# A change to a kernel

A Trainium2 kernel in Tile for eight cores. Each change is traced through the code before it is run; then its result is given, and at the end why.

## The inputs

From the reference program:

~~~python
kernel_name = 'mk_decoder_postln_d1_seqx_r8_f3acb7'
~~~

The reference program's inputs, by name, type and shape, before any split over the cores:

~~~text
x: bfloat16 [4, 256, 256]
ctx_1024: bfloat16 [4, 256, 128]
L0_attn_Wq: bfloat16 [256, 256]
L0_attn_Wk: bfloat16 [256, 256]
L0_attn_Wv: bfloat16 [256, 256]
L0_attn_Wo: bfloat16 [256, 256]
L0_attn_lambda_q1: bfloat16 [8]
L0_attn_lambda_k1: bfloat16 [8]
L0_attn_lambda_q2: bfloat16 [8]
L0_attn_lambda_k2: bfloat16 [8]
L0_attn_subln_weight: bfloat16 [16]
L0_xattn_Wq: bfloat16 [128, 128]
L0_xattn_bq: bfloat16 [128]
L0_xattn_Wk: bfloat16 [128, 128]
L0_xattn_bk: bfloat16 [128]
L0_ffn_w_gate: bfloat16 [1024, 256]
L0_ffn_w_up: bfloat16 [1024, 256]
L0_ffn_w_down: bfloat16 [256, 1024]
~~~

## The kernel

This version passes the check below.

~~~python
import math
import concourse.bass as bass
import concourse.tile as tile
from concourse import mybir
from concourse.libnrt import get_dma_mask_from_physical, logical_to_physical_core_id, PhysicalAddress
F32 = mybir.dt.float32
BF = mybir.dt.bfloat16
I32 = mybir.dt.int32
ALU = mybir.AluOpType
ACTF = mybir.ActivationFunctionType
AX = mybir.AxisListType
ENG = mybir.EngineType
LAMBDA_INIT = 0.8 - 0.6 * math.exp(-0.3 * 12)
EPS = 1e-5
NEG = -30000.0
BIG = 3.4028234e38
GROUP = [list(range(8))]
ARRIVE = [(0, 1, 1), (2, 1, 1), (1, 1, 1), (3, 1, 1)]
def input_shard_spec():
    return {
        "x": (("core_a", "core_b"), None, None),
        "ctx_1024": (("core_a", "core_b"), None, None),
        "L0_ffn_w_gate": (("core_a", "core_b", "hbm"), None),
        "L0_ffn_w_up": (("core_a", "core_b", "hbm"), None),
        "L0_ffn_w_down": (None, ("core_a", "core_b", "hbm")),
    }
def kernel(tc, ins, outs):
    nc = tc.nc
    out = outs[0]
    with (
        tc.tile_pool(name="const", bufs=1) as cp,
        tc.tile_pool(name="work", bufs=1) as wp,
        tc.tile_pool(name="small", bufs=2) as sp,
        tc.tile_pool(name="ps_sc", bufs=2, space=bass.MemoryType.PSUM) as ps_sc,
        tc.tile_pool(name="ps_av", bufs=1, space=bass.MemoryType.PSUM) as ps_av,
        tc.tile_pool(name="ps_ms", bufs=2, space=bass.MemoryType.PSUM) as ps_ms,
        tc.manual_schedule(engines={ENG.PE, ENG.DVE, ENG.Activation, ENG.Pool, ENG.SP}),
    ):
        body(tc, nc, ins, out, cp, wp, sp, ps_sc, ps_av, ps_ms)
def body(tc, nc, ins, out, cp, wp, sp, ps_sc, ps_av, ps_ms):
    V, S, G, PE, SY = nc.vector, nc.scalar, nc.gpsimd, nc.tensor, nc.sync
    def rows(a):
        return a.rearrange("(c p) d -> p c d", p=128)
    def ms(shape, dt=F32):
        return ps_ms.tile(shape, dt, tag="ms", name="ms")
    def sc(shape=(128, 2, 512), dt=F32):
        return ps_sc.tile(list(shape), dt, tag="sc", name="sc")
    PW = ps_av.tile([128, 512], F32, tag="pw", name="pw")
    P0 = ps_av.tile([128, 512], F32, tag="p0", name="p0")
    xin = cp.tile([128, 2, 256], BF, name="xin")
    wk = cp.tile([128, 2, 256], BF, name="wk")
    wq = cp.tile([128, 2, 256], BF, name="wq")
    wv = cp.tile([128, 2, 256], BF, name="wv")
    wo = cp.tile([128, 2, 256], BF, name="wo")
    ctx = cp.tile([128, 2, 128], BF, name="ctx")
    xw = cp.tile([128, 2, 128], BF, name="xw")
    bqk = cp.tile([128, 2], BF, name="bqk")
    b32 = cp.tile([128, 2], F32, name="b32")
    ffl = cp.tile([128, 3, 256], BF, name="ffl")
    lamv = cp.tile([128, 4, 8], BF, name="lamv")
    gcol = cp.tile([128, 1], BF, name="gcol")
    SY.dma_start(out=xin[:], in_=rows(ins["x"][0]))
    S.dma_start(out=wq[:], in_=rows(ins["L0_attn_Wq"][:, :]))
    S.preload_act_table_set("natural_log_exp_and_others")
    for j, n in enumerate(["lambda_q1", "lambda_k1", "lambda_q2", "lambda_k2"]):
        S.dma_start(out=lamv[:, j, :], in_=bass.AP(tensor=ins[f"L0_attn_{n}"], offset=0, ap=[[0, 128], [1, 8]]))
    SY.dma_start(out=wk[:], in_=rows(ins["L0_attn_Wk"][:, :]))
    SY.dma_start(out=wv[:], in_=rows(ins["L0_attn_Wv"][:, :]))
    SY.dma_start(out=ctx[:], in_=rows(ins["ctx_1024"][0]))
    SY.dma_start(out=xw[:, 0, :], in_=ins["L0_xattn_Wq"][:, :])
    SY.dma_start(out=xw[:, 1, :], in_=ins["L0_xattn_Wk"][:, :])
    SY.dma_start(out=bqk[:, 0:1], in_=ins["L0_xattn_bq"][:].unsqueeze(1))
    SY.dma_start(out=bqk[:, 1:2], in_=ins["L0_xattn_bk"][:].unsqueeze(1))
    SY.dma_start(out=ffl[:, 0, :], in_=ins["L0_ffn_w_gate"][:, :])
    SY.dma_start(out=ffl[:, 1, :], in_=ins["L0_ffn_w_up"][:, :])
    SY.dma_start(out=ffl[:, 2, :].rearrange("p (c h) -> p c h", c=2), in_=rows(ins["L0_ffn_w_down"][:, :]))
    SY.dma_start(out=wo[:], in_=rows(ins["L0_attn_Wo"][:, :]))
    SY.dma_start(out=gcol[:], in_=bass.AP(tensor=ins["L0_attn_subln_weight"], offset=0, ap=[[0, 8], [1, 16], [1, 1]]))
    wz = cp.tile([128, 384], BF, name="wz")
    I2 = cp.tile([128, 130], BF, name="I2")
    TR = cp.tile([128, 130], BF, name="TR")
    S_own = cp.tile([128, 64], BF, name="S_own")
    nmk = cp.tile([128, 64], BF, name="nmk")
    msk = cp.tile([128, 64], BF, name="msk")
    dm = cp.tile([128, 4], F32, name="dm")
    CM = cp.tile([128, 2, 256], BF, name="CM")
    ON = cp.tile([128, 128], BF, name="ON")
    one_c = cp.tile([128, 1], BF, name="one_c")
    V.memset(one_c[:], 1.0)
    ip = cp.tile([128, 4], I32, name="ip")
    ik = cp.tile([128, 4], I32, name="ik")
    E0 = [wp.tile([128, 16, 128], BF, name=f"E0_{c}") for c in range(2)]
    E1 = wp.tile([128, 32, 128], BF, name="E1")
    va = wp.tile([128, 2, 16, 17], BF, name="va")
    eps_h = cp.tile([128, 1], F32, name="eps_h")
    eps_2 = cp.tile([128, 1], F32, name="eps_2")
    eps_3 = cp.tile([128, 1], F32, name="eps_3")
    V.memset(wz[:], 0.0)
    V.memset(CM[:], -1.0 / 256.0)
    V.memset(eps_h[:], 16.0 * EPS)
    V.memset(eps_2[:], EPS * EPS)
    V.memset(eps_3[:], EPS)
    pid = G.partition_id()
    par = pid % 2
    G.iota(ip[:], pattern=[[0, 4]], base=0, channel_multiplier=1)
    G.iota(ik[:], pattern=[[1, 4]], base=0, channel_multiplier=0)
    G.memset(I2[:], 1.0)
    G.affine_select(out=I2[:], in_=I2[:], pattern=[[1, 130]], compare_op=ALU.is_equal, fill=0.0, base=0, channel_multiplier=-1)
    G.tensor_copy(out=S_own[:], in_=I2[:, bass.ds(par, 64, step=2)])
    G.memset(TR[:], 0.0)
    G.affine_select(out=TR[:], in_=TR[:], pattern=[[1, 130]], compare_op=ALU.is_ge, fill=NEG, base=0, channel_multiplier=-1)
    G.tensor_copy(out=nmk[:], in_=TR[:, bass.ds(par, 64, step=2)])
    G.tensor_scalar(out=msk[:], in0=nmk[:], scalar1=0.0, scalar2=None, op0=ALU.is_equal)
    G.memset(va[:, :, :, 16:17], 1.0)
    V.memset(E1[:, 0:16, 0:64], 0.0)
    V.memset(E1[:, 16:32, 0:64], 0.0)
    V.memset(ON[:], 1.0 / 256.0)
    for c in range(2):
        V.tensor_tensor(out=CM[:, c, c * 128:(c + 1) * 128], in0=CM[:, c, c * 128:(c + 1) * 128], in1=I2[:, 0:128], op=ALU.add)
    ident = I2[:, 0:128]
    V.tensor_scalar(out=ip[:], in0=ip[:], scalar1=3, scalar2=3, op0=ALU.arith_shift_right, op1=ALU.bitwise_and)
    V.tensor_tensor(out=dm[:], in0=ip[:], in1=ik[:], op=ALU.is_equal)
    V.tensor_scalar(out=dm[:], in0=dm[:], scalar1=8 ** -0.5, scalar2=None, op0=ALU.mult)
    def warm(n, bank, first=False):
        for _ in range(n):
            PE.matmul(bank[:, 288:512], lhsT=wz[:, 0:128], rhs=wz[:, 128:352], start=first, stop=True, skip_group_check=True)
    xT = wp.tile([128, 2, 256], BF, name="xT")
    xoT = wp.tile([128, 2, 128], BF, name="xoT")
    wT = {n: wp.tile([128, 2, 256], BF, name=f"w{n}T") for n in "qkvo"}
    kT = wp.tile([128, 2, 256], BF, name="kT")
    qx = wp.tile([128, 2, 4, 128], BF, name="qx")
    warm(10, PW, True)
    p = sc((128, 2, 256), BF)
    for c in range(2):
        for d in range(2):
            PE.transpose(p[:, d, c * 128:(c + 1) * 128], xin[:, c, d * 128:(d + 1) * 128], ident)
    V.tensor_copy(out=xT[:], in_=p[:])
    p = ms([128, 2, 128])
    for d in range(2):
        for c in range(2):
            PE.matmul(p[:, d, c * 64:(c + 1) * 64], lhsT=xin[:, c, d * 128:(d + 1) * 128], rhs=S_own[:], start=True, stop=True)
    S.copy(out=xoT[:], in_=p[:])
    def wtr(n, src, e, ps, copy):
        for d in range(2):
            PE.transpose(ps[:, d, :], src[:, e, d * 128:(d + 1) * 128], ident)
        copy(out=wT[n][:, :, e * 128:(e + 1) * 128], in_=ps[:])
    def qproj(e, p):
        for d in range(2):
            PE.matmul(p, lhsT=wT["q"][:, d, e * 128:(e + 1) * 128], rhs=xoT[:, d, :], start=d == 0, stop=d == 1)
        V.tensor_tensor(
            out=qx[:, e, :, :],
            in0=p.unsqueeze(1).broadcast_to([128, 4, 128]),
            in1=dm[:].unsqueeze(2).broadcast_to([128, 4, 128]),
            op=ALU.mult,
        )
    def kproj(e, p, copy):
        for d in range(2):
            PE.matmul(p, lhsT=wT["k"][:, d, e * 128:(e + 1) * 128], rhs=xT[:, d, :], start=d == 0, stop=d == 1)
        copy(out=kT[:, e, :], in_=p)
    wtr("q", wq, 0, ms([128, 2, 128], BF), V.tensor_copy)
    wtr("k", wk, 0, sc((128, 2, 128), BF), S.copy)
    wtr("q", wq, 1, ms([128, 2, 128], BF), V.tensor_copy)
    qproj(0, P0[:, 0:128])
    kproj(0, PW[:, 0:256], S.copy)
    lp = cp.tile([128, 2, 8], F32, name="lp")
    ls = cp.tile([128, 2], F32, name="ls")
    V.tensor_tensor(out=lp[:], in0=lamv[:, 0::2, :], in1=lamv[:, 1::2, :], op=ALU.mult)
    wtr("k", wk, 1, ms([128, 2, 128], BF), V.tensor_copy)
    pav = [t[:, 0:272].rearrange("p (u j) -> p u j", j=17) for t in (P0, PW)]
    def bias(p, n):
        for b in range(2):
            PE.matmul(
                p[:, b, 0:n].rearrange("p (k t) -> p k t", k=4)[:, :, 0:64],
                lhsT=ident, rhs=nmk[:].unsqueeze(1).broadcast_to([128, 4, 64]), start=False, stop=True, skip_group_check=True)
    def scores0(c, h, mask):
        p = sc()
        for b in range(2):
            r = 32 * (2 * h + b)
            PE.matmul(p[:, b, :], lhsT=kT[r:r + 32, c, 0:128], rhs=qx[r:r + 32, c, :, :], start=True, stop=mask != "pe", skip_group_check=True)
        if mask == "pe":
            bias(p, 512)
        S.activation(out=E0[c][:, 8 * h:8 * h + 8, :], in_=p[:].rearrange("p g (k t) -> p (g k) t", k=4), func=ACTF.Exp)
    def mask0(c, h, eng):
        md = E0[c][:, 8 * h:8 * h + 8, 0:64]
        eng.tensor_tensor(out=md, in0=md, in1=msk[:].unsqueeze(1).broadcast_to([128, 8, 64]), op=ALU.mult)
    def scores1(h):
        p = sc()
        for c in range(2):
            for b in range(2):
                r = 32 * (2 * h + b)
                PE.matmul(
                    p[:, b, 256 * c:256 * c + 256], lhsT=kT[r:r + 32, c, 128:256], rhs=qx[r:r + 32, c, :, 64:128],
                    start=c == 0, stop=True, skip_group_check=True)
        bias(p, 256)
        S.activation(out=E1[:, 16 * h:16 * h + 16, 64:128], in_=p[:].rearrange("p b (k t) -> p (b k) t", k=8), func=ACTF.Exp)
    def mask1(h, c, eng):
        for b in range(2):
            u = 16 * h + 8 * b + 4 * c
            md = E1[:, u:u + 4, 64:128]
            eng.tensor_tensor(out=md, in0=md, in1=msk[:].unsqueeze(1).broadcast_to([128, 4, 64]), op=ALU.mult)
    def av(c, h):
        for s in range(2):
            for u in range(8 * h, 8 * h + 8):
                E = E0[c][:, u, :] if s == 0 else E1[:, 8 * (u // 4) + 4 * c + u % 4, :]
                PE.matmul(
                    pav[c][:, u, :], lhsT=E, rhs=va[:, s, 8 * c + u // 2, :],
                    start=(s == 0 and u == 0), stop=s == 1, skip_group_check=True)
    ob = wp.tile([128, 16, 16], BF, name="ob")
    onT = wp.tile([128, 2, 128], BF, name="onT")
    dd = wp.tile([128, 16, 16], BF, name="dd")
    hm = wp.tile([128, 16], F32, name="hm")
    nlam = cp.tile([128, 1], F32, name="nlam")
    rden = wp.tile([128, 32], F32, name="rden")
    yb = [wp.tile([128, nb, 2, 256], BF, name=f"yb{g}") for g, (_, _, nb) in enumerate(ARRIVE)]
    ok = wp.tile([128, 64], BF, name="ok")
    cnt = wp.tile([1, 1], F32, name="cnt")
    def diff(src, h0, nh):
        r = rden[:, 2 * h0:2 * (h0 + nh)]
        V.reciprocal(out=r, in_=src[:, :, 16])
        yield
        on = sp.tile([128, 2 * nh, 16], F32, tag=f"on{h0}", name="on")
        V.tensor_tensor(out=on[:], in0=src[:, :, 0:16], in1=r.unsqueeze(2).broadcast_to([128, 2 * nh, 16]), op=ALU.mult)
        yield
        o4 = on[:].rearrange("p (h two) j -> p h two j", two=2)
        d = dd[:, h0:h0 + nh, :]
        V.scalar_tensor_tensor(out=d, in0=o4[:, :, 1, :], scalar=nlam[:], in1=o4[:, :, 0, :], op0=ALU.mult, op1=ALU.add)
        yield
        sq = sp.tile([128, nh, 16], BF, tag=f"sq{h0}", name="sq")
        V.tensor_tensor(out=sq[:], in0=d, in1=d, op=ALU.mult)
        yield
        V.tensor_reduce(out=hm[:, h0:h0 + nh], in_=sq[:], axis=AX.X, op=ALU.add)
        yield
    def hscale(h0, nh):
        m = hm[:, h0:h0 + nh]
        S.activation(out=m, in_=m, func=ACTF.Ln, bias=eps_h[:])
        S.activation(out=m, in_=m, func=ACTF.Exp, scale=-0.5)
    def safe_attention():
        TQ = wp.tile([128, 258], F32, name="TQ")
        M01 = wp.tile([128, 256], I32, name="M01")
        B0 = wp.tile([128, 256], F32, name="B0")
        on = wp.tile([128, 32, 16], F32, name="on_s")
        G.memset(TQ[:], 1.0)
        G.affine_select(out=TQ[:], in_=TQ[:], pattern=[[-1, 258]], compare_op=ALU.is_ge, fill=0.0, base=1, channel_multiplier=2)
        G.tensor_copy(out=M01[:], in_=TQ[:, bass.ds(1 - par, 256)])
        G.tensor_scalar(out=B0[:], in0=M01[:], scalar1=-1.0, scalar2=BIG, op0=ALU.add, op1=ALU.mult)
        gi = wp.tile([128, 4], I32, name="gi")
        gm = wp.tile([128, 4], F32, name="gm")
        G.iota(gi[:], pattern=[[0, 4]], base=0, channel_multiplier=1)
        V.tensor_scalar(out=gi[:], in0=gi[:], scalar1=5, scalar2=None, op0=ALU.arith_shift_right)
        V.tensor_tensor(out=gm[:], in0=gi[:], in1=ik[:], op=ALU.is_equal)
        with tc.For_i(0, 4) as j:
            for g in range(4):
                for kp in range(2):
                    qz = sp.tile([128, 128], BF, tag="qz", name="qz")
                    sA = sp.tile([128, 256], F32, tag="sA", name="sA")
                    sB = sp.tile([128, 256], F32, tag="sB", name="sB")
                    fin = sp.tile([128, 256], I32, tag="fin", name="fin")
                    pe_ = sp.tile([128, 256], F32, tag="pe_", name="pe_")
                    pb = sp.tile([128, 256], BF, tag="pb", name="pb")
                    mt = sp.tile([128, 1], F32, tag="mt", name="mt")
                    dn = sp.tile([128, 1], F32, tag="dn", name="dn")
                    eT = sp.tile([128, 2, 128], BF, tag="eT", name="eT")
                    pS = (PW, P0)[kp][:, 0:256]
                    V.tensor_scalar(
                        out=qz[:], in0=qx[:].rearrange("p c k t -> p (c k) t")[:, bass.ds(2 * j + kp, 1), :].rearrange("p o t -> p (o t)"),
                        scalar1=gm[:, g:g + 1], scalar2=None, op0=ALU.mult)
                    PE.matmul(pS, lhsT=qz[:], rhs=kT[:, bass.ds(j // 2, 1), :].rearrange("p o s -> p (o s)"), start=True, stop=True)
                    V.tensor_copy(out=sA[:], in_=pS)
                    V.tensor_tensor(out=fin[:], in0=sA[:], in1=sA[:], op=ALU.is_equal)
                    V.tensor_tensor(out=fin[:], in0=fin[:], in1=M01[:], op=ALU.mult)
                    V.tensor_scalar(out=sA[:], in0=sA[:], scalar1=BIG, scalar2=-BIG, op0=ALU.min, op1=ALU.max)
                    V.tensor_copy(out=sB[:], in_=B0[:])
                    V.copy_predicated(out=sB[:], mask=fin[:], data=sA[:])
                    V.tensor_reduce(out=mt[:], in_=sB[:], axis=AX.X, op=ALU.max, negate=True)
                    S.activation(out=pe_[:], in_=sB[:], func=ACTF.Exp, bias=mt[:])
                    V.tensor_tensor(out=pe_[:], in0=pe_[:], in1=M01[:], op=ALU.mult)
                    V.tensor_reduce(out=dn[:], in_=pe_[:], axis=AX.X, op=ALU.add)
                    V.reciprocal(out=dn[:], in_=dn[:])
                    V.tensor_scalar(out=pb[:], in0=pe_[:], scalar1=dn[:], scalar2=None, op0=ALU.mult)
                    pt = ms([128, 2, 128], BF)
                    for c in range(2):
                        PE.transpose(pt[:, c, :], pb[:, c * 128:(c + 1) * 128], ident)
                    S.copy(out=eT[:], in_=pt[:])
                    po_ = ms([128, 16])
                    for c in range(2):
                        PE.matmul(
                            po_[:], lhsT=eT[:, c, :],
                            rhs=va[:, c, bass.ds(8 * (j // 2) + (j % 2) + 2 * g, 1), 0:16].rearrange("p o j -> p (o j)"),
                            start=c == 0, stop=c == 1)
                    S.copy(out=on[:, bass.ds(16 * (j // 2) + 2 * (j % 2) + 4 * g + kp, 1), :], in_=po_[:].unsqueeze(1))
        o4 = on[:].rearrange("p (h two) j -> p h two j", two=2)
        V.scalar_tensor_tensor(out=dd[:], in0=o4[:, :, 1, :], scalar=nlam[:], in1=o4[:, :, 0, :], op0=ALU.mult, op1=ALU.add)
        sq = wp.tile([128, 16, 16], BF, name="sq_s")
        V.tensor_tensor(out=sq[:], in0=dd[:], in1=dd[:], op=ALU.mult)
        V.tensor_reduce(out=hm[:], in_=sq[:], axis=AX.X, op=ALU.add)
        hscale(0, 16)
    G.tensor_copy(out=b32[:], in_=bqk[:])
    V.tensor_reduce(out=ls[:], in_=lp[:], axis=AX.X, op=ALU.add)
    S.activation(out=ls[:], in_=ls[:], func=ACTF.Exp)
    G.tensor_tensor(out=nlam[:], in0=ls[:, 1:2], in1=ls[:, 0:1], op=ALU.subtract)
    G.tensor_scalar(out=nlam[:], in0=nlam[:], scalar1=-LAMBDA_INIT, scalar2=None, op0=ALU.add)
    pq = ms([128, 128])
    qproj(1, pq[:])
    scores0(0, 0, None)
    mask0(0, 0, G)
    scores0(0, 1, "pe")
    kproj(1, PW[:, 0:256], V.tensor_copy)
    p = ms([128, 2, 256], BF)
    for c in range(2):
        for d in range(2):
            PE.transpose(p[:, d, c * 128:(c + 1) * 128], wv[:, c, d * 128:(d + 1) * 128], ident)
    V.tensor_copy(out=wT["v"][:], in_=p[:])
    scores1(0)
    mask1(0, 1, G)
    for c in range(2):
        p = ms([128, 256])
        for d in range(2):
            PE.matmul(p[:], lhsT=xT[:, d, c * 128:(c + 1) * 128], rhs=wT["v"][:, d, :], start=d == 0, stop=d == 1)
        V.tensor_copy(out=va[:, c, :, 0:16], in_=p[:].rearrange("p (h j) -> p h j", h=16))
    scores1(1)
    mask1(1, 1, G)
    cT = wp.tile([128, 2, 256], BF, name="cT")
    p = ms([128, 2, 256], BF)
    for c in range(2):
        PE.transpose(p[:, 0, c * 128:(c + 1) * 128], ctx[:, c, :], ident)
    for j in range(2):
        PE.transpose(p[:, 1, j * 128:(j + 1) * 128], xw[:, j, :], ident)
    V.tensor_copy(out=cT[:], in_=p[:])
    scores0(1, 0, "pe")
    xqk = wp.tile([128, 2, 256], BF, name="xqk")
    p = ms([128, 2, 256])
    for j in range(2):
        PE.matmul(p[:, j, :], lhsT=cT[:, 1, j * 128:(j + 1) * 128], rhs=cT[:, 0, :], start=True, stop=True)
    V.tensor_scalar(out=xqk[:, 0, :], in0=p[:, 0, :], scalar1=b32[:, 0:1], scalar2=None, op0=ALU.add)
    V.tensor_scalar(out=xqk[:, 1, :], in0=p[:, 1, :], scalar1=b32[:, 1:2], scalar2=None, op0=ALU.add)
    gs = cp.tile([128, 1], F32, name="gs")
    G.tensor_scalar(out=gs[:], in0=gcol[:], scalar1=(1.0 - LAMBDA_INIT) * 4.0, scalar2=None, op0=ALU.mult)
    av(0, 0)
    scores0(1, 1, "pe")
    pen = ms([128, 2, 256])
    for c in range(2):
        PE.matmul(pen[:, c, :], lhsT=xqk[:, 0, c * 128:(c + 1) * 128], rhs=xqk[:, 1, :], start=True, stop=True)
    nmx = sp.tile([128, 2], F32, name="nmx")
    V.tensor_reduce(out=nmx[:], in_=pen[:], axis=AX.X, op=ALU.max, negate=True)
    av(0, 1)
    av(1, 0)
    xp = wp.tile([128, 2, 256], BF, name="xp")
    xs = sp.tile([128, 2], F32, name="xs")
    for c in range(2):
        S.activation(out=xp[:, c, :], in_=pen[:, c, :], func=ACTF.Exp, bias=nmx[:, c:c + 1], accum_out=xs[:, c:c + 1])
    av(1, 1)
    g0 = diff(pav[0], 0, 8)
    g1 = diff(pav[1], 8, 8)
    next(g0)
    next(g0)
    next(g0)
    next(g1)
    next(g0)
    next(g1)
    next(g0)
    V.reciprocal(out=xs[:], in_=xs[:])
    next(g1)
    next(g1)
    next(g1)
    G.tensor_scalar(out=ok[:, 0:32], in0=rden[:], scalar1=1e-30, scalar2=None, op0=ALU.is_ge)
    G.tensor_scalar(out=ok[:, 32:64], in0=rden[:], scalar1=1e20, scalar2=None, op0=ALU.is_le)
    CS = wp.tile([128, 2, 256], BF, name="CS")
    for c in range(2):
        G.tensor_scalar(out=CS[:, c, :], in0=CM[:, c, :], scalar1=xs[:, c:c + 1], scalar2=None, op0=ALU.mult)
    po = ms([128, 2, 256])
    for e in range(2):
        for c in range(2):
            PE.matmul(po[:, e, :], lhsT=wo[:, c, e * 128:(e + 1) * 128], rhs=CM[:, c, :], start=c == 0, stop=c == 1)
    S.activation(out=wT["o"][:], in_=po[:], func=ACTF.Copy, scale=gs[:])
    mine = wp.tile([128, 768], BF, name="mine")
    wall = wp.tile([128, 8, 768], BF, name="wall")
    p = sc((128, 1024))
    for j in range(4):
        PE.matmul(p[:, j * 128:(j + 1) * 128], lhsT=ffl[:, j // 2, (j % 2) * 128:(j % 2) * 128 + 128], rhs=ident, start=j == 0, stop=j == 3, skip_group_check=True)
    for c in range(2):
        PE.matmul(p[:, 512:768], lhsT=ffl[:, 2, c * 128:(c + 1) * 128], rhs=CM[:, c, :], start=c == 0, stop=c == 1)
    pc = ms([1, 64])
    PE.matmul(pc[:], lhsT=one_c[:], rhs=ok[:], start=True, stop=True)
    jk = wp.tile([1, 64], F32, name="jk")
    S.activation(out=jk[:], in_=pc[:], func=ACTF.Copy, accum_out=cnt[:])
    hscale(0, 16)
    S.copy(out=mine[:], in_=p[:, 0:768])
    with tc.collective(replica_groups=GROUP, shared_outs=[wall[:]], sems=1) as cc:
        inc = cc.remote_dma_broadcast_einops(wall[:], mine[:], remote_sem=cc.sems[0], repeat="R p f -> S p R f")
        cc.wait_inc(cc.sems[0], inc, acquire=[wall[:]])
    p1 = sc((128, 2, 128))
    for n in range(2):
        for d in range(2):
            PE.matmul(p1[:, n, :], lhsT=CM[:, d, n * 128:(n + 1) * 128], rhs=xoT[:, d, :], start=(n == 0 and d == 0), stop=False, skip_group_check=True)
    xaT = wp.tile([128, 2, 256], BF, name="xaT")
    px = ms([128, 2, 256])
    for n in range(2):
        for c in range(2):
            PE.matmul(px[:, n, :], lhsT=xp[:, c, n * 128:(n + 1) * 128], rhs=CS[:, c, :], start=c == 0, stop=c == 1)
    S.copy(out=xaT[:], in_=px[:])
    cv = nc.values_load(cnt[:].bitcast(I32), engines=[ENG.PE, ENG.DVE, ENG.Activation, ENG.Pool, ENG.SP], skip_runtime_bounds_check_because="only compared")
    with tc.If(cv != 0x46000000):
        safe_attention()
    pT = sc((128, 2, 128), BF)
    for c in range(2):
        V.tensor_tensor(
            out=ob[:, 8 * c:8 * c + 8, :], in0=dd[:, 8 * c:8 * c + 8, :],
            in1=hm[:, 8 * c:8 * c + 8].unsqueeze(2).broadcast_to([128, 8, 16]), op=ALU.mult)
    for c in range(2):
        PE.transpose(pT[:, c, :], ob[:, 8 * c:8 * c + 8, :].rearrange("p h j -> p (h j)"), ident)
    V.tensor_copy(out=onT[:], in_=pT[:])
    for c in range(2):
        for n in range(2):
            PE.matmul(p1[:, n, :], lhsT=wT["o"][:, c, n * 128:(n + 1) * 128], rhs=onT[:, c, :], start=False, stop=c == 1 and n == 1, skip_group_check=True)
    c1T = wp.tile([128, 2, 128], BF, name="c1T")
    V.tensor_copy(out=c1T[:], in_=p1[:])
    s1 = wp.tile([128, 2, 128], BF, name="s1")
    s2 = wp.tile([128, 2, 128], BF, name="s2")
    S.activation(out=s1[:], in_=c1T[:], func=ACTF.Square, scale=EPS ** 0.5)
    warm(3, P0)
    p2 = sc()
    for n in range(2):
        PE.matmul(p2[:, n, 0:128], lhsT=ident, rhs=c1T[:, n, :], start=True, stop=False)
    for n in range(2):
        for d in range(2):
            PE.matmul(p2[:, n, 0:128], lhsT=xaT[:, d, n * 128:(n + 1) * 128], rhs=c1T[:, d, :], start=False, stop=d == 1)
    pst = ms([128, 128])
    for d in range(2):
        PE.matmul(pst[:], lhsT=ON[:], rhs=s1[:, d, :], start=d == 0, stop=False)
    warm(2, P0)
    S.activation(out=s2[:], in_=p2[:, :, 0:128], func=ACTF.Square)
    for d in range(2):
        PE.matmul(pst[:], lhsT=ON[:], rhs=s2[:, d, :], start=False, stop=d == 1)
    rs = wp.tile([128, 128], F32, name="rs")
    S.activation(out=rs[:], in_=pst[:], func=ACTF.Ln, bias=eps_2[:])
    S.activation(out=rs[:], in_=rs[:], func=ACTF.Exp, scale=-0.5)
    S.preload_act_table(ACTF.Silu)
    x2T = wp.tile([128, 2, 128], BF, name="x2T")
    V.tensor_tensor(out=x2T[:], in0=p2[:, :, 0:128], in1=rs[:].unsqueeze(1).broadcast_to([128, 2, 128]), op=ALU.mult)
    warm(7, P0)
    for t in yb:
        G.memset(t[:], 0.0)
    hT = wp.tile([128, 8, 128], BF, name="hT")
    sg = wp.tile([128, 8, 128], BF, name="sg")
    pd = P0[:, 0:256]
    for q in range(4):
        if q == 2:
            pgu = [ms([128, 2, 128])[:], ms([128, 2, 128])[:]]
        else:
            t = sc()
            pgu = [t[:, w, 0:256].rearrange("p (r t) -> p r t", r=2) for w in range(2)]
        for w in range(2):
            for r in range(2):
                for d in range(2):
                    PE.matmul(
                        pgu[w][:, r, :],
                        lhsT=wall[:, 2 * q + r, w * 256 + d * 128:w * 256 + (d + 1) * 128],
                        rhs=x2T[:, d, :], start=(d == 0 and r == 0), stop=(d == 1 and r == 1), skip_group_check=True)
        if q == 3:
            for d in range(2):
                PE.matmul(pd, lhsT=x2T[:, d, :], rhs=CM[:, d, :], start=d == 0, stop=False, skip_group_check=True)
        S.activation(out=sg[:, 2 * q:2 * q + 2, :], in_=pgu[0], func=ACTF.Silu)
        V.tensor_tensor(out=hT[:, 2 * q:2 * q + 2, :], in0=sg[:, 2 * q:2 * q + 2, :], in1=pgu[1], op=ALU.mult)
    S.preload_act_table_set("natural_log_exp_and_others")
    for r in range(8):
        PE.matmul(pd, lhsT=hT[:, r, :], rhs=wall[:, r, 512:768], start=False, stop=r == 7, skip_group_check=True)
    junk = wp.tile([128, 256], BF, name="junk")
    ss3 = sp.tile([128, 1], F32, name="ss3")
    S.activation(out=junk[:], in_=pd, func=ACTF.Square, accum_out=ss3[:])
    S.activation(out=ss3[:], in_=ss3[:], func=ACTF.Ln, scale=1.0 / 256.0, bias=eps_3[:])
    S.activation(out=ss3[:], in_=ss3[:], func=ACTF.Exp, scale=-0.5)
    y = wp.tile([128, 256], BF, name="y")
    V.tensor_scalar(out=y[:], in0=pd, scalar1=ss3[:], scalar2=None, op0=ALU.mult)
    with tc.collective(replica_groups=GROUP, shared_outs=[t[:] for t in yb], sems=len(ARRIVE)) as cc:
        for arm in tc.SwitchCoreId([ENG.Pool], n=128):
            rank = arm.logical % 8
            chip = arm.logical - rank
            phys = [logical_to_physical_core_id(chip + r, arm.node_id_4) for r in range(8)]
            dst = PhysicalAddress.from_phys(phys[0], node_id=arm.node_id_4)
            masks = [get_dma_mask_from_physical(a, dst.phys) for a in phys]
            for g, (b0, step, nb) in enumerate(ARRIVE):
                bs = [b0 + step * i for i in range(nb)]
                if rank // 2 in bs:
                    cc.remote_dma(
                        yb[g][:, bs.index(rank // 2), rank % 2, :], y[:], remote_sem=cc.sems[g], pid=dst.pnc, routing_id=dst.rid,
                        dma_engine_mask=masks[rank])
            if rank == 0:
                for g, (b0, step, nb) in enumerate(ARRIVE):
                    n = sum(masks[2 * (b0 + step * i) + q].bit_count() for i in range(nb) for q in range(2))
                    cc.wait_inc(cc.sems[g], n, acquire=[yb[g][:]])
    for g, (b0, step, nb) in enumerate(ARRIVE):
        (SY, S)[g % 2].dma_start(
            out=out[b0:b0 + step * nb:step, :, :].rearrange("b (i q) d -> i b q d", q=2), in_=yb[g][:])
~~~

## The check

Each version is built for the chip and then run in the instruction-level simulator with its race detector on. The run must end, and the outputs must be finite and agree with the reference within bounds. A version can fail by a data race, a semaphore race, a deadlock, NaN or inf, wrong values, a read of memory that it has not written, or a refusal by the build. The simulator fills memory that was never written with NaN and refuses most reads of bytes that still belong to an earlier tile. Tile gives a tile its slot at its first write; tiles of one tag take their slots in the order in which the code first writes them, while other ready work may be reordered; a deadlock over slots is found when the kernel is built.

## Change 1, to the kernel above

~~~diff
--- before.py
+++ after.py
@@ -62,8 +62,6 @@
     SY.dma_start(out=xin[:], in_=rows(ins["x"][0]))
     S.dma_start(out=wq[:], in_=rows(ins["L0_attn_Wq"][:, :]))
     S.preload_act_table_set("natural_log_exp_and_others")
-    for j, n in enumerate(["lambda_q1", "lambda_k1", "lambda_q2", "lambda_k2"]):
-        S.dma_start(out=lamv[:, j, :], in_=bass.AP(tensor=ins[f"L0_attn_{n}"], offset=0, ap=[[0, 128], [1, 8]]))
     SY.dma_start(out=wk[:], in_=rows(ins["L0_attn_Wk"][:, :]))
     SY.dma_start(out=wv[:], in_=rows(ins["L0_attn_Wv"][:, :]))
     SY.dma_start(out=ctx[:], in_=rows(ins["ctx_1024"][0]))
@@ -71,6 +69,8 @@
     SY.dma_start(out=xw[:, 1, :], in_=ins["L0_xattn_Wk"][:, :])
     SY.dma_start(out=bqk[:, 0:1], in_=ins["L0_xattn_bq"][:].unsqueeze(1))
     SY.dma_start(out=bqk[:, 1:2], in_=ins["L0_xattn_bk"][:].unsqueeze(1))
+    for j, n in enumerate(["lambda_q1", "lambda_k1", "lambda_q2", "lambda_k2"]):
+        SY.dma_start(out=lamv[:, j, :], in_=bass.AP(tensor=ins[f"L0_attn_{n}"], offset=0, ap=[[0, 128], [1, 8]]))
     SY.dma_start(out=ffl[:, 0, :], in_=ins["L0_ffn_w_gate"][:, :])
     SY.dma_start(out=ffl[:, 1, :], in_=ins["L0_ffn_w_up"][:, :])
     SY.dma_start(out=ffl[:, 2, :].rearrange("p (c h) -> p c h", c=2), in_=rows(ins["L0_ffn_w_down"][:, :]))
@@ -112,6 +112,9 @@
     G.tensor_copy(out=nmk[:], in_=TR[:, bass.ds(par, 64, step=2)])
     G.tensor_scalar(out=msk[:], in0=nmk[:], scalar1=0.0, scalar2=None, op0=ALU.is_equal)
     G.memset(va[:, :, :, 16:17], 1.0)
+    yb = [wp.tile([128, nb, 2, 256], BF, name=f"yb{g}") for g, (_, _, nb) in enumerate(ARRIVE)]
+    for t in yb:
+        G.memset(t[:], 0.0)
     V.memset(E1[:, 0:16, 0:64], 0.0)
     V.memset(E1[:, 16:32, 0:64], 0.0)
     V.memset(ON[:], 1.0 / 256.0)
@@ -164,7 +167,6 @@
     kproj(0, PW[:, 0:256], S.copy)
     lp = cp.tile([128, 2, 8], F32, name="lp")
     ls = cp.tile([128, 2], F32, name="ls")
-    V.tensor_tensor(out=lp[:], in0=lamv[:, 0::2, :], in1=lamv[:, 1::2, :], op=ALU.mult)
     wtr("k", wk, 1, ms([128, 2, 128], BF), V.tensor_copy)
     pav = [t[:, 0:272].rearrange("p (u j) -> p u j", j=17) for t in (P0, PW)]
     def bias(p, n):
@@ -211,7 +213,6 @@
     hm = wp.tile([128, 16], F32, name="hm")
     nlam = cp.tile([128, 1], F32, name="nlam")
     rden = wp.tile([128, 32], F32, name="rden")
-    yb = [wp.tile([128, nb, 2, 256], BF, name=f"yb{g}") for g, (_, _, nb) in enumerate(ARRIVE)]
     ok = wp.tile([128, 64], BF, name="ok")
     cnt = wp.tile([1, 1], F32, name="cnt")
     def diff(src, h0, nh):
@@ -295,10 +296,6 @@
         V.tensor_reduce(out=hm[:], in_=sq[:], axis=AX.X, op=ALU.add)
         hscale(0, 16)
     G.tensor_copy(out=b32[:], in_=bqk[:])
-    V.tensor_reduce(out=ls[:], in_=lp[:], axis=AX.X, op=ALU.add)
-    S.activation(out=ls[:], in_=ls[:], func=ACTF.Exp)
-    G.tensor_tensor(out=nlam[:], in0=ls[:, 1:2], in1=ls[:, 0:1], op=ALU.subtract)
-    G.tensor_scalar(out=nlam[:], in0=nlam[:], scalar1=-LAMBDA_INIT, scalar2=None, op0=ALU.add)
     pq = ms([128, 128])
     qproj(1, pq[:])
     scores0(0, 0, None)
@@ -310,15 +307,6 @@
         for d in range(2):
             PE.transpose(p[:, d, c * 128:(c + 1) * 128], wv[:, c, d * 128:(d + 1) * 128], ident)
     V.tensor_copy(out=wT["v"][:], in_=p[:])
-    scores1(0)
-    mask1(0, 1, G)
-    for c in range(2):
-        p = ms([128, 256])
-        for d in range(2):
-            PE.matmul(p[:], lhsT=xT[:, d, c * 128:(c + 1) * 128], rhs=wT["v"][:, d, :], start=d == 0, stop=d == 1)
-        V.tensor_copy(out=va[:, c, :, 0:16], in_=p[:].rearrange("p (h j) -> p h j", h=16))
-    scores1(1)
-    mask1(1, 1, G)
     cT = wp.tile([128, 2, 256], BF, name="cT")
     p = ms([128, 2, 256], BF)
     for c in range(2):
@@ -326,7 +314,19 @@
     for j in range(2):
         PE.transpose(p[:, 1, j * 128:(j + 1) * 128], xw[:, j, :], ident)
     V.tensor_copy(out=cT[:], in_=p[:])
-    scores0(1, 0, "pe")
+    V.tensor_tensor(out=lp[:], in0=lamv[:, 0::2, :], in1=lamv[:, 1::2, :], op=ALU.mult)
+    scores1(0)
+    mask1(0, 1, G)
+    for c in range(2):
+        p = ms([128, 256])
+        for d in range(2):
+            PE.matmul(p[:], lhsT=xT[:, d, c * 128:(c + 1) * 128], rhs=wT["v"][:, d, :], start=d == 0, stop=d == 1)
+        V.tensor_copy(out=va[:, c, :, 0:16], in_=p[:].rearrange("p (h j) -> p h j", h=16))
+    V.tensor_reduce(out=ls[:], in_=lp[:], axis=AX.X, op=ALU.add)
+    S.activation(out=ls[:], in_=ls[:], func=ACTF.Exp)
+    G.tensor_tensor(out=nlam[:], in0=ls[:, 1:2], in1=ls[:, 0:1], op=ALU.subtract)
+    G.tensor_scalar(out=nlam[:], in0=nlam[:], scalar1=-LAMBDA_INIT, scalar2=None, op0=ALU.add)
+    scores1(1)
     xqk = wp.tile([128, 2, 256], BF, name="xqk")
     p = ms([128, 2, 256])
     for j in range(2):
@@ -334,6 +334,20 @@
     V.tensor_scalar(out=xqk[:, 0, :], in0=p[:, 0, :], scalar1=b32[:, 0:1], scalar2=None, op0=ALU.add)
     V.tensor_scalar(out=xqk[:, 1, :], in0=p[:, 1, :], scalar1=b32[:, 1:2], scalar2=None, op0=ALU.add)
     gs = cp.tile([128, 1], F32, name="gs")
+    scores0(1, 0, "pe")
+    mine = wp.tile([128, 768], BF, name="mine")
+    wall = wp.tile([128, 8, 768], BF, name="wall")
+    for j in range(4):
+        PE.matmul(PW[:, j * 128:(j + 1) * 128], lhsT=ffl[:, j // 2, (j % 2) * 128:(j % 2) * 128 + 128], rhs=ident, start=j == 0, stop=j == 3, skip_group_check=True)
+    p = ms([128, 256])
+    for c in range(2):
+        PE.matmul(p[:], lhsT=ffl[:, 2, c * 128:(c + 1) * 128], rhs=CM[:, c, :], start=c == 0, stop=c == 1)
+    V.tensor_copy(out=mine[:, 0:512], in_=PW[:])
+    V.tensor_copy(out=mine[:, 512:768], in_=p[:])
+    with tc.collective(replica_groups=GROUP, shared_outs=[wall[:]], sems=1) as cc:
+        inc = cc.remote_dma_broadcast_einops(wall[:], mine[:], remote_sem=cc.sems[0], repeat="R p f -> S p R f")
+        cc.wait_inc(cc.sems[0], inc, acquire=[wall[:]])
+    mask1(1, 1, G)
     G.tensor_scalar(out=gs[:], in0=gcol[:], scalar1=(1.0 - LAMBDA_INIT) * 4.0, scalar2=None, op0=ALU.mult)
     av(0, 0)
     scores0(1, 1, "pe")
@@ -366,28 +380,17 @@
     G.tensor_scalar(out=ok[:, 32:64], in0=rden[:], scalar1=1e20, scalar2=None, op0=ALU.is_le)
     CS = wp.tile([128, 2, 256], BF, name="CS")
     for c in range(2):
-        G.tensor_scalar(out=CS[:, c, :], in0=CM[:, c, :], scalar1=xs[:, c:c + 1], scalar2=None, op0=ALU.mult)
+        V.tensor_scalar(out=CS[:, c, :], in0=CM[:, c, :], scalar1=xs[:, c:c + 1], scalar2=None, op0=ALU.mult)
     po = ms([128, 2, 256])
     for e in range(2):
         for c in range(2):
             PE.matmul(po[:, e, :], lhsT=wo[:, c, e * 128:(e + 1) * 128], rhs=CM[:, c, :], start=c == 0, stop=c == 1)
     S.activation(out=wT["o"][:], in_=po[:], func=ACTF.Copy, scale=gs[:])
-    mine = wp.tile([128, 768], BF, name="mine")
-    wall = wp.tile([128, 8, 768], BF, name="wall")
-    p = sc((128, 1024))
-    for j in range(4):
-        PE.matmul(p[:, j * 128:(j + 1) * 128], lhsT=ffl[:, j // 2, (j % 2) * 128:(j % 2) * 128 + 128], rhs=ident, start=j == 0, stop=j == 3, skip_group_check=True)
-    for c in range(2):
-        PE.matmul(p[:, 512:768], lhsT=ffl[:, 2, c * 128:(c + 1) * 128], rhs=CM[:, c, :], start=c == 0, stop=c == 1)
     pc = ms([1, 64])
     PE.matmul(pc[:], lhsT=one_c[:], rhs=ok[:], start=True, stop=True)
     jk = wp.tile([1, 64], F32, name="jk")
     S.activation(out=jk[:], in_=pc[:], func=ACTF.Copy, accum_out=cnt[:])
     hscale(0, 16)
-    S.copy(out=mine[:], in_=p[:, 0:768])
-    with tc.collective(replica_groups=GROUP, shared_outs=[wall[:]], sems=1) as cc:
-        inc = cc.remote_dma_broadcast_einops(wall[:], mine[:], remote_sem=cc.sems[0], repeat="R p f -> S p R f")
-        cc.wait_inc(cc.sems[0], inc, acquire=[wall[:]])
     p1 = sc((128, 2, 128))
     for n in range(2):
         for d in range(2):
@@ -397,10 +400,10 @@
     for n in range(2):
         for c in range(2):
             PE.matmul(px[:, n, :], lhsT=xp[:, c, n * 128:(n + 1) * 128], rhs=CS[:, c, :], start=c == 0, stop=c == 1)
-    S.copy(out=xaT[:], in_=px[:])
     cv = nc.values_load(cnt[:].bitcast(I32), engines=[ENG.PE, ENG.DVE, ENG.Activation, ENG.Pool, ENG.SP], skip_runtime_bounds_check_because="only compared")
     with tc.If(cv != 0x46000000):
         safe_attention()
+    S.copy(out=xaT[:], in_=px[:])
     pT = sc((128, 2, 128), BF)
     for c in range(2):
         V.tensor_tensor(
@@ -438,8 +441,6 @@
     x2T = wp.tile([128, 2, 128], BF, name="x2T")
     V.tensor_tensor(out=x2T[:], in0=p2[:, :, 0:128], in1=rs[:].unsqueeze(1).broadcast_to([128, 2, 128]), op=ALU.mult)
     warm(7, P0)
-    for t in yb:
-        G.memset(t[:], 0.0)
     hT = wp.tile([128, 8, 128], BF, name="hT")
     sg = wp.tile([128, 8, 128], BF, name="sg")
     pd = P0[:, 0:256]
~~~

### Trace

1. The hunks, in order.
- Four `lamv` DMAs move from `S` to `SY`, after the `bqk` loads.
- `yb` allocation and its `G.memset` move to the prologue, after the `va` ones column.
- `lp` multiply moves on V from before `wtr("k", wk, 1, ...)` to after the `cT` copy.
- The old `yb` list is removed.
- The `ls`/`nlam` chain moves to after the `va` copies.
- `scores1(0)`, `mask1(0, 1, G)`, the `va` block and `scores1(1)` move after `cT`; `scores0(1, 0, "pe")` moves after `xqk`. Tags `sc` and `ms`.
- FFN weight transposes go into `PW` (512 columns) and one `ms` tile instead of one `sc` tile; V instead of S writes `mine`; the collective on `wall` moves before `mask1(1, 1, G)`.
- `CS` moves from G to V.
- The old FFN block, its `S.copy` and the old collective are removed.
- `S.copy(out=xaT[:], in_=px[:])` moves below the `If`.
- The late `yb` memset is removed.

2. `lamv`: are all bytes written before the read? Four DMAs, j = 0..3, each fill `lamv[:, j, :]`, 128x8. The V multiply reads `0::2` and `1::2`, all four rows, and is traced after the DMAs. Tile derives that wait from the tile accesses, so queue order is not relied upon. The source pattern is unchanged.

3. `yb`: can a peer's bytes be overwritten by the memset? The memset is now traced long before `tc.collective(..., shared_outs=[t[:] for t in yb], ...)`, so core 0's zeros precede its offer of the buffers. On the other ranks the output DMA reads zeros. Each has shape [128,1,2,256], four names, written in full by `t[:]`. Nothing between uses `yb`. Moving it earlier widens the gap from memset to remote write. Closed by the memset's place above that collective.

4. `lp`, `ls`, `nlam`: does a reader come too early, or does an engine wait in a ring? V order: `cT` copy, `lp`, two `va` copies, `ls` reduce. S order: scores1(0) Exp, `ls` Exp, scores1(1) Exp. G order: mask1(0,1), `nlam` subtract, `nlam` add. The `ls` Exp waits for V, whose `va` copies wait for PE matmuls issued after scores1(0) and before scores1(1). None of those waits for the `ls` Exp. The first reader of `nlam` is `diff`, far below. No ring.

5. Slots of `sc` (2 bufs, 2 banks each). First-write order after the prologue, up to the FFN loop, is s0(0,0), s0(0,1), s1(0), s1(1), s0(1,0), s0(1,1), p1, pT, p2. s1(0) needs the slot of s0(0,0), freed by an earlier Exp. s1(1) needs s0(0,1)'s. s0(1,0) needs s1(0)'s, freed by the Exp that precedes the `ls` Exp on S. s0(1,1) needs s1(1)'s, whose Exp follows the `ls` Exp, which step 4 showed will finish. p1 and pT take the two slots left by s0(1,0) and s0(1,1); p2 needs one, freed by `onT` or `c1T`, both earlier on V. Dropping one `sc` tile causes no shortage.

6. Slots of `ms` (2 bufs, one bank each): pq, wv, cT, va0, va1, xqk, ffl-down, pen, po, pc, px. V drains them in the same order: the wv copy, cT copy, va0, va1, the xqk pair, then `mine[:, 512:768]`. ffl-down takes va1's or va0's slot, both already copied in V order. pen takes the xqk slot after both tensor_scalars, which it also needs for data. pen stays until the S Exps; po takes ffl-down's slot, pc takes pen's, px takes po's after the `wT["o"]` activation. Size: [128,256] fp32 is 1 KiB, inside a bank.

7. px now lives across the `If`. Can `safe_attention` starve? It allocates `pt` and `po_` under `ms`; px holds one slot, leaving one. In body g=0, kp=0: PE writes `pt`, S copies `eT` (last read of `pt`), PE writes `po_` only after it needs `eT`, then S copies `on`. One slot serves each in turn; `po_` needs `eT` anyway, so the extra slot wait adds no ring. Bodies g=1, kp=1 and the last, g=3, kp=1, repeat this, and the next trip of j begins with both released. Slots come from a free pool, so `po_` need not take px's slot. The only instruction freeing px is after the `If`, and nothing inside needs it. Nothing in the branch writes px, and `xaT` is first read by the p2 matmuls, after the copy.

8. `PW` reuse: who else owns that bank? Writers in order: warm, kproj(0), kproj(1), the four FFN matmuls, av(1,0), av(1,1). `kproj(1, PW[:, 0:256], V.tensor_copy)` is drained before the FFN matmuls by the tracked write-after-read. Matmul j=0 has start=True and clears the bank's bits. j=1 writes columns 128:256 with start=False: bits clear, so it overwrites; likewise 256:384 and 384:512. The Trainium skill's PSUM page states this: clearing is per bank and quadrant, and unset bits overwrite. All 512 columns are written before `V.tensor_copy(out=mine[:, 0:512], in_=PW[:])`.

9. Does av(1,·) accumulate onto FFN leftovers? av(1,0) at s=0, u=0 has start=True and clears the whole bank. u=1 overwrites its 17 columns, through u=7; s=1 adds. av(1,1), u=8..15, has start=False at s=0 with bits still clear, since nothing else writes `PW` in between; it overwrites, then s=1 adds. The leftover in columns 272:512 is not read by `pav[1]`. Bank collision between V's read of `PW` and av(1,0) is prevented by the tracked dependency, since it is one tile.

10. `mine`/`wall` values: columns 0:512 hold gate d=0, d=1, up d=0, d=1, as j runs 0..3; 512:768 hold the down product, c=0 start, c=1 stop. That matches the old layout and the later indices `w * 256 + d * 128` and `512:768`. `CM` is complete: its V adds precede everything here. `ffl` comes by DMA with a tracked wait. Both V copies read PSUM and write bf16 SBUF, which is legal. The broadcast source `mine` is fully written before the broadcast is traced.

11. Early collective: does a wait depend on work behind it? Even if Pool stops at `cc.wait_inc`, behind it come mask1(1,1), `gs`, `ok`. The sends need PE up to the FFN matmuls and V up to the `mine` copies. V before that needs `b32` (G, earlier) and `ls`, which needs S up to the scores1(1) region. None needs mask1(1,1) or `gs`. Every core issues its broadcast before its own wait, so peers do not form a ring. One broadcast pairs with one `wait_inc` on the same `cc.sems[0]`; the old pair was removed together. `wall` has no earlier local access and its PE reads come after the acquire.

12. Late mask and reordered scores: `av(1, 1)` is the first reader of E1 rows with h=1, c=1, and mask1(1,1) is traced above it. av(1,0) reads h=0, c=1 rows, masked by mask1(0,1). The c=0 rows of E1 still get `bias(p, 256)`. E0[1] is written by scores0(1,0) and (1,1) before av(1,0) and av(1,1).

13. `CS` on V: `CM` bf16 and `xs` fp32 [128,1], SBUF only, legal. `V.reciprocal(out=xs[:], ...)` precedes it with several V operations between, and Tile adds the wait. The px matmul reads `CS` afterwards.

14. Ranking: the riskiest new accesses are the reuse of `PW` and px held across the branch. The first closes with `start=(s == 0 and u == 0)` on av(1,0) plus the tracked copy; the second with `S.copy(out=eT[:], in_=pt[:])` freeing the single slot before `po_`. The internals of the collective are not printed, but its pairing is intact. No fault was found, so the forecast is a pass.

Verdict before the run: it passes the check (chance of passing: 88 in 100).

### Result

The version deadlocked.

~~~text
concourse.bass_interp.DeadlockException: Deadlock detected!
Tile ms_537 (needed by I-488, BassTileConditionalBlock from kernel.py::404) is waiting for a slot of tag 'ms' (without tag= or offset=, a tile's tag is its name) of pool 'ps_ms' (bufs=2); only 1 of that tag's slots is held (by ms_476), but this control-flow block can't start until as many are free as its body uses.
If the tiles on a line above must be live at the same time, raise bufs= for their tag or give some of them another tag.
Core 0, ins I-768, InstTensorCopy from kernel.py::406 deadlocked waiting for instruction I-488, BassTileConditionalBlock from kernel.py::404 to start in instruction I-768
Core 0, ins I-770, InstTensorTensor from kernel.py::409 deadlocked waiting for instruction I-767, InstActivation from kernel.py::237 to complete in instruction I-770
Core 0, ins I-770, InstTensorTensor from kernel.py::409 deadlocked waiting for instruction I-762, InstTensorScalarPtr from kernel.py::293 to complete in instruction I-770
Core 0, ins I-770, InstTensorTensor from kernel.py::409 deadlocked waiting for instruction I-488, BassTileConditionalBlock from kernel.py::404 to start in instruction I-770
Core 0, ins I-771, InstTensorTensor from kernel.py::409 deadlocked waiting for instruction I-767, InstActivation from kernel.py::237 to complete in instruction I-771
Core 0, ins I-771, InstTensorTensor from kernel.py::409 deadlocked waiting for instruction I-762, InstTensorScalarPtr from kernel.py::293 to complete in instruction I-771
Core 0, ins I-771, InstTensorTensor from kernel.py::409 deadlocked waiting for instruction I-770, InstTensorTensor from kernel.py::409 to start in instruction I-771
Core 0, ins I-772, InstMatmult from kernel.py::413 deadlocked waiting for instruction I-770, InstTensorTensor from kernel.py::409 to complete in instruction I-772
[cut]
~~~

## Trying a fix

Step 7 let `pt` and `po_` share one slot. The message refuses that: "this control-flow block can't start until as many are free as its body uses". The body of the `If` (I-488, line 404) uses both `ms` slots, and one is held by ms_476, likely `px`. The only read of `px` is `S.copy(out=xaT[:], in_=px[:])`, which the change moved below the `If`. The copy, likely I-768 at line 406, waits for I-488 to start, and I-488 waits for the slot that the copy frees. A repair must finish reading `px` before the block. Moving the copy back does so without new PSUM. A separate tag would need a ninth bank: `sc` takes four, `PW` and `P0` two, `ms` two. No other `ms` tile crosses the `If`.

~~~diff
--- before.py
+++ after.py
@@ -401,8 +401,8 @@
         for c in range(2):
             PE.matmul(px[:, n, :], lhsT=xp[:, c, n * 128:(n + 1) * 128], rhs=CS[:, c, :], start=c == 0, stop=c == 1)
+    S.copy(out=xaT[:], in_=px[:])
     cv = nc.values_load(cnt[:].bitcast(I32), engines=[ENG.PE, ENG.DVE, ENG.Activation, ENG.Pool, ENG.SP], skip_runtime_bounds_check_because="only compared")
     with tc.If(cv != 0x46000000):
         safe_attention()
-    S.copy(out=xaT[:], in_=px[:])
     pT = sc((128, 2, 128), BF)
     for c in range(2):
~~~

With the copy above the `If`, `pc` is released by the `jk` activation and `px` by the copy, so both `ms` slots are free when the block starts. The copy waits only for the `px` matmuls, whose inputs `xp` and `CS` are made earlier, so it adds no ring. `p1` still crosses the block, but the body uses no `sc` tile. What remains is a second fault hidden so far, in the early broadcast or the reuse of `PW`; neither shows one in the code. Chance of passing: 90 in 100.

The patched version passed the check.

The run confirms that with the copy above the `If` the version passes; the patched version was not run on a chip. The patch cures the fault. It gives up one move of the change: the copy again precedes the branch on S. "A repair must finish reading `px` before the block" is false. A new tag would need a ninth bank, but by the printed slot counts `px` could be a tile of the existing tag `sc`, which the body does not use, with the copy left below.

## Why change 1 failed

A conditional block in Tile is scheduled as a discrete unit, so the free slots its body uses must be there before it starts. The rule is the message's own. Before the change the copy to `xaT` stood above the load of `cnt`, and so released its slot ahead of the branch.

On a chip. The build stops while the instructions are being ordered, so no program exists and nothing reaches a chip.

The trace in hindsight. Step 7 reached the right place and closed it wrongly. It argued "One slot serves each in turn" by walking `pt`, `eT`, `po_` inside the branch. That assumed a block may start with fewer free slots than its body uses, with nothing to support it.

The printed code gave the sum: `bufs=2` for `ps_ms`, `ms` calls in the body that use both slots, one slot held by `px`.

Step 7's clause "The only instruction freeing px is after the `If`" is true and describes the fault; the words after it, "nothing inside needs it", are false, since the block needs that slot to start. Step 14 repeated the closure, naming the `eT` copy. Step 5's count of `sc` tiles holds. Step 11 has a slip that did not decide the run: V's reduce into `ls` reads only `lp`, which V wrote, so it does not need S; S is needed through the Exps that free the `sc` slots for PE. Step 8's list of the writers of `PW` leaves out `pS` in `safe_attention`, which uses that bank for `kp` = 0; it is traced after the last read of `pav[1]`, so this did not decide the run either. The patched version kept the early collective and the reuse of `PW`, and passed.

To carry over. When a change moves the last read of a pooled tile past a Tile `If`, add the slots held across the block by tiles its body does not use to those of that tag its body uses, and compare with `bufs`. Do not count on the body reusing one slot in turn: per the message, the block starts only when as many are free as its body uses.
